# Work moved between the GpSimd and Vector queues (first normalisation, cross-attention weight residuals), and Tensor-queue work reordered at the attention and FFN stage ends

A Trainium2 kernel in raw Bass, reviewed for correctness before it was run.

## The reference

~~~python
import numpy as np
import jax
import jax.numpy as jnp
def _softmax(x, axis=-1):
    return jax.nn.softmax(x, axis=axis)
def _gelu(x):
    return jax.nn.gelu(x, approximate=True)
def _silu(x):
    return jax.nn.silu(x)
def _sigmoid(x):
    return jax.nn.sigmoid(x)
def _layernorm(x, axis=-1, eps=1e-05):
    m = jnp.mean(x, axis=axis, keepdims=True)
    v = jnp.var(x, axis=axis, keepdims=True)
    return (x - m) / jnp.sqrt(v + eps)
def _scatter_add(tgt, idx, src, axis=0):
    return tgt.at[idx].add(src)
def _segment_sum(src, seg, n):
    return jax.ops.segment_sum(src, seg, n)
kernel_name = 'mk_perceiver_d1_seqx_r2_772d72'
def setup_inputs(seed: int=0):
    np.random.seed(seed)
    _w = jnp.asarray
    def _rec_inputs():
        import jax
        import jax.numpy as jnp
        _rk = jax.random.key(seed)
        x = 7.22e-05 + 1 * jax.random.normal(jax.random.fold_in(_rk, 1), (16, 64, 1024), jnp.float32)
        _lenS = 64 - jax.random.randint(jax.random.fold_in(_rk, 7), (16,), 0, max(1, 64 // 4) + 1, jnp.int32)
        _lenS2 = 1601 - jax.random.randint(jax.random.fold_in(_rk, 8), (16,), 0, max(1, 1601 // 4) + 1, jnp.int32)
        _ctx_512P = jax.random.normal(jax.random.fold_in(_rk, 11), (16, 16, 256), jnp.float32)
        _ctx_512c = jax.random.dirichlet(jax.random.fold_in(_rk, 511), 0.3 * jnp.ones((16,), jnp.float32), (16, 1601))
        _ctx_512t = jnp.einsum('bsk,bkd->bsd', _ctx_512c, _ctx_512P)
        _ctx_512t = _ctx_512t * jax.lax.rsqrt(jnp.mean(jnp.square(_ctx_512t)) + 1e-12) * 0.953939
        ctx_512 = -0.000514642 + 1.00011 * (_ctx_512t + 0.3 * jax.random.normal(jax.random.fold_in(_rk, 611), (16, 1601, 256), jnp.float32))
        return (x, ctx_512)
    x, ctx_512 = _rec_inputs()
    def _L0_xattn_setup():
        import jax, jax.numpy as jnp
        import numpy as np
        B, S, H, NH, L = (2, 1024, 1024, 16, 256)
        HD = H // NH
        key = jax.random.key(seed)
        k1, k2, k3, k4, k5 = jax.random.split(key, 5)
        scale = 0.02
        return {'q': jax.random.normal(k1, (B, S, H), dtype=jnp.float32), 'latent_kv': jax.random.normal(k2, (B, S, L), dtype=jnp.float32), 'Wq': jax.random.normal(k3, (H, H), dtype=jnp.float32) * scale, 'Wkv_expand': jax.random.normal(k4, (2 * H, L), dtype=jnp.float32) * scale, 'Wout': jax.random.normal(k5, (H, H), dtype=jnp.float32) * scale}
    _L0_xattn_all = _L0_xattn_setup()
    _L0_xattn_in = {k: v for k, v in _L0_xattn_all.items() if k in ('Wq', 'Wkv_expand', 'Wout')}
    del _L0_xattn_all
    def _L0_attn_setup():
        import jax, jax.numpy as jnp
        import numpy as np
        IN_FEATURES = 1024
        HEAD_NUM = 64
        D = IN_FEATURES // HEAD_NUM
        SCALE = float(np.sqrt(D))
        key = jax.random.key(seed)
        ks = jax.random.split(key, 9)
        F = IN_FEATURES
        x = jax.random.normal(ks[0], (4, 512, F), dtype=jnp.float32)
        w = lambda k: jax.random.normal(k, (F, F), dtype=jnp.float32) * 0.02
        b = lambda k: jax.random.normal(k, (F,), dtype=jnp.float32) * 0.01
        return {'x': x, 'Wq': w(ks[1]), 'bq': b(ks[2]), 'Wk': w(ks[3]), 'bk': b(ks[4]), 'Wv': w(ks[5]), 'bv': b(ks[6]), 'Wo': w(ks[7]), 'bo': b(ks[8])}
    _L0_attn_all = _L0_attn_setup()
    _L0_attn_in = {k: v for k, v in _L0_attn_all.items() if k in ('Wq', 'bq', 'Wk', 'bk', 'Wv', 'bv', 'Wo', 'bo')}
    del _L0_attn_all
    def _L0_ffn_setup():
        import jax, jax.numpy as jnp
        import numpy as np
        key = jax.random.key(seed)
        k1, k2, k3, k4, k5 = jax.random.split(key, 5)
        B, L, H, N = (2, 1024, 1024, 4096)
        x = jax.random.normal(k1, (B, L, H), dtype=jnp.float32)
        W0 = jax.random.normal(k2, (N, H), dtype=jnp.float32) * (1.0 / np.sqrt(H))
        bias0 = jax.random.normal(k3, (N,), dtype=jnp.float32) * 0.02
        W1 = jax.random.normal(k4, (H, N), dtype=jnp.float32) * (1.0 / np.sqrt(N))
        bias1 = jax.random.normal(k5, (H,), dtype=jnp.float32) * 0.02
        return {'x': x, 'W0': W0, 'bias0': bias0, 'W1': W1, 'bias1': bias1}
    _L0_ffn_all = _L0_ffn_setup()
    _L0_ffn_in = {k: v for k, v in _L0_ffn_all.items() if k in ('W0', 'bias0', 'W1', 'bias1')}
    del _L0_ffn_all
    return {'x': x, 'ctx_512': ctx_512, 'L0_xattn_Wq': _L0_xattn_in['Wq'], 'L0_xattn_Wkv_expand': _L0_xattn_in['Wkv_expand'], 'L0_xattn_Wout': _L0_xattn_in['Wout'], 'L0_attn_Wq': _L0_attn_in['Wq'], 'L0_attn_bq': _L0_attn_in['bq'], 'L0_attn_Wk': _L0_attn_in['Wk'], 'L0_attn_bk': _L0_attn_in['bk'], 'L0_attn_Wv': _L0_attn_in['Wv'], 'L0_attn_bv': _L0_attn_in['bv'], 'L0_attn_Wo': _L0_attn_in['Wo'], 'L0_attn_bo': _L0_attn_in['bo'], 'L0_ffn_W0': _L0_ffn_in['W0'], 'L0_ffn_bias0': _L0_ffn_in['bias0'], 'L0_ffn_W1': _L0_ffn_in['W1'], 'L0_ffn_bias1': _L0_ffn_in['bias1']}
def reference(x, ctx_512, L0_xattn_Wq, L0_xattn_Wkv_expand, L0_xattn_Wout, L0_attn_Wq, L0_attn_bq, L0_attn_Wk, L0_attn_bk, L0_attn_Wv, L0_attn_bv, L0_attn_Wo, L0_attn_bo, L0_ffn_W0, L0_ffn_bias0, L0_ffn_W1, L0_ffn_bias1):
    import jax
    import jax.numpy as jnp
    def _L0_xattn_ref(q, latent_kv, Wq, Wkv_expand, Wout):
        import jax, jax.numpy as jnp
        import numpy as np
        B, S, H, NH, L = (2, 1024, 1024, 16, 256)
        HD = H // NH
        b, sq, _ = q.shape
        sk = latent_kv.shape[1]
        qp = q @ Wq.T
        kv = latent_kv @ Wkv_expand.T
        k, v = jnp.split(kv, 2, axis=-1)
        qh = qp.reshape(b, sq, NH, HD).transpose(0, 2, 1, 3)
        kh = k.reshape(b, sk, NH, HD).transpose(0, 2, 1, 3)
        vh = v.reshape(b, sk, NH, HD).transpose(0, 2, 1, 3)
        inv_sqrt_d = 1.0 / jnp.sqrt(jnp.float32(HD))
        scores = jnp.einsum('bhqd,bhkd->bhqk', qh, kh) * inv_sqrt_d
        causal = jnp.tril(jnp.ones((sq, sk), dtype=bool))
        scores = jnp.where(causal, scores, jnp.finfo(scores.dtype).min)
        attn = jax.nn.softmax(scores, axis=-1)
        out = jnp.einsum('bhqk,bhkd->bhqd', attn, vh)
        out = out.transpose(0, 2, 1, 3).reshape(b, sq, H)
        return out @ Wout.T
    def _L0_attn_ref(x, Wq, bq, Wk, bk, Wv, bv, Wo, bo):
        import jax, jax.numpy as jnp
        import numpy as np
        IN_FEATURES = 1024
        HEAD_NUM = 64
        D = IN_FEATURES // HEAD_NUM
        SCALE = float(np.sqrt(D))
        B, S, F = x.shape
        d = D
        h = F // d
        q = x @ Wq + bq
        k = x @ Wk + bk
        v = x @ Wv + bv
        def to_heads(t):
            return t.reshape(B, S, d, h).transpose(0, 2, 1, 3)
        q, k, v = (to_heads(q), to_heads(k), to_heads(v))
        scores = jnp.einsum('bdsh,bdth->bdst', q, k) / SCALE
        weights = jax.nn.softmax(scores, axis=-1)
        feats = jnp.einsum('bdst,bdth->bdsh', weights, v)
        feats = feats.transpose(0, 2, 1, 3).reshape(B, S, F)
        return feats @ Wo + bo
    def _L0_ffn_ref(x, W0, bias0, W1, bias1):
        import jax, jax.numpy as jnp
        import numpy as np
        B, L, H = x.shape
        X = x.reshape(-1, H).astype(jnp.float16)
        D = jnp.dot(X.astype(jnp.float32), W0.T) + bias0
        D = jax.nn.gelu(D, approximate=False).astype(jnp.float16)
        E = jnp.dot(D.astype(jnp.float32), W1.T) + bias1
        return E.astype(jnp.float16).reshape(B, L, H)
    x = x + _L0_xattn_ref(_layernorm(x, axis=-1), ctx_512, L0_xattn_Wq, L0_xattn_Wkv_expand, L0_xattn_Wout)
    x = x + _L0_attn_ref(_layernorm(x, axis=-1), L0_attn_Wq, L0_attn_bq, L0_attn_Wk, L0_attn_bk, L0_attn_Wv, L0_attn_bv, L0_attn_Wo, L0_attn_bo)
    x = x + _L0_ffn_ref(_layernorm(x, axis=-1), L0_ffn_W0, L0_ffn_bias0, L0_ffn_W1, L0_ffn_bias1)
    return x
_drawn_inputs = setup_inputs
def setup_inputs(seed=0):
    import zlib
    import numpy as np
    out = dict(_drawn_inputs(seed))
    spreads = {}
    factors = {'L0_xattn_Wq': 6.073,
     'L0_attn_bq': 64.0,
     'L0_attn_bk': 64.0,
     'L0_attn_bv': 8.0,
     'L0_attn_bo': 6.488,
     'L0_ffn_bias0': 5.492,
     'L0_ffn_bias1': 3.747}
    for name, (base, spread) in spreads.items():
        noise = np.random.default_rng([zlib.crc32(name.encode()), seed]).standard_normal(out[name].shape)
        drawn = base * np.exp(spread * noise) if base else spread * noise
        out[name] = jnp.asarray(drawn.astype(out[name].dtype))
    for name, factor in factors.items():
        out[name] = (out[name] * factor).astype(out[name].dtype)
    return out
~~~

## The kernel before

This version passed the check below.

Parts that the change does not touch are left out, as marked.

~~~python
from contextlib import ExitStack
import numpy as np
import concourse.bass as bass
from concourse import mybir
F32 = mybir.dt.float32
F32R = mybir.dt.float32r
F16 = mybir.dt.float16
ALU = mybir.AluOpType
ACT = mybir.ActivationFunctionType
AX = mybir.AxisListType
P = 128
BATCHES, SEQ, HIDDEN = 16, 64, 1024
CTX = 256
FFN = 4096
HEAD_DIM = 64
LN_EPS = 1e-5
MASKED = -3.0e38
KB = HIDDEN // P
CKB = CTX // P
PAIRS = HIDDEN // (2 * HEAD_DIM)
TOKENS = BATCHES * SEQ // 2
TT = TOKENS // P
HB = BATCHES // 2
FB = FFN // P
FKB = FB // KB
SLOTS = 4
STAGES = [("cross", 0), ("cross", 1), ("self", 0), ("self", 1), ("ffn", 0), ("ffn", 1)]
ATTN_STAGES = 4
O_BANKS = [j % 3 for j in range(KB)]
O_PER_BANK = [O_BANKS.count(b) for b in range(3)]
PRODUCTS = 3 * PAIRS + KB
T_USES = PAIRS + KB // 2
FFN_TILES = FB + KB * FKB
# ... lines 34 to 38 left out
    return products_before(i) + 3 * PAIRS + j
def bank_uses_before(i, b):
    attn = min(i, ATTN_STAGES) * (PAIRS + O_PER_BANK[b])
    return attn + (max(i - ATTN_STAGES, 0) * (FB + KB) // 2 if b < 2 else 0)
def pair_t_uses(i, p):
    return T_USES * i + p
def o_t_uses(i, j):
    return T_USES * i + PAIRS + j // 2
def ffn_t_uses(i, o):
    return T_USES * ATTN_STAGES + (i - ATTN_STAGES) * KB // 2 + o // 2
def ln_tiles(n, t):
    return TT * n + t
def xn_by_vector(n, t):
    return t // 2 if n == 0 else TT // 2 + TT * (n - 1) + t
def o_slot(kind, j):
    return ((2, 3, 0, 1) if kind == "cross" else (3, 0, 1, 2))[j % 4]
def slot_uses_before(i, s):
    n = 0
    for k in range(i):
        kind = STAGES[k][0]
        if kind == "cross":
            n += 2 + (PAIRS if s < 2 else 0)
        elif kind == "self":
            n += 2 + (PAIRS if s < 3 else 0)
        else:
            n += FFN_TILES // SLOTS
# ... lines 65 to 70 left out
def build(nc, x, ctxT, xWq, xWkv, xWo, sWq, sWk, sWv, sWo, fW, bq, bk, bv, bo, b0, b1, out):
    with ExitStack() as stack:
        def sb(name, shape, dt):
            return stack.enter_context(nc.sbuf_tensor(name, shape, dt))
        def psum(name, cols=512):
            return stack.enter_context(nc.psum_tensor(name, [P, cols], F32))
        def sem(name):
            return stack.enter_context(nc.semaphore(name))
# ... lines 79 to 128 left out
        t_full = [sem("t_full0"), sem("t_full1")]
        t_taken = [sem("t_taken0"), sem("t_taken1")]
        ln_full = [sem("ln_full0"), sem("ln_full1")]
        ln_hi = [sem("ln_hi0"), sem("ln_hi1")]
        ln_taken = [sem("ln_taken0"), sem("ln_taken1")]
        s_full, s_taken = sem("s_full"), sem("s_taken")
        av_full, av_taken = sem("av_full"), sem("av_taken")
        v_hi_done, pd_hi_done = sem("v_hi_done"), sem("pd_hi_done")
        at_hi_done = sem("at_hi_done")
        exp_done, probs_ready = sem("exp_done"), sem("probs_ready")
        soft_step, ln_step = sem("soft_step"), sem("ln_step")
        var_done, rstd_done, xn_done = sem("var_done"), sem("rstd_done"), sem("xn_done")
        xn_by_pool_done = sem("xn_by_pool_done")
        gel_done, hidden_done = sem("gel_done"), sem("hidden_done")
        e_done, res_done = sem("e_done"), sem("res_done")
        const_set, const_done = sem("const_set"), sem("const_done")
        pd_cleared = sem("pd_cleared")
        stored = sem("stored")
        START = 1
        def wait(eng, s, value):
            if not (isinstance(value, int) and value <= 0):
                eng.wait_ge(s, value)
        def pair_tiles(i):
            return [(0, 0), (1, 2)] if STAGES[i][0] == "cross" else [(0, 0), (1, 1), (2, 2)]
        def pair_source(i, p, s):
            if STAGES[i][0] == "cross":
                return (xWq, xWkv)[s][bass.ds(p, 1)]
            return (sWq, sWk, sWv)[s][bass.ds(p, 1)]
        def tile_cols(i, s, in_pairs=True):
            return 2 * CKB if in_pairs and STAGES[i][0] == "cross" and s == 1 else KB
        block = stack.enter_context(nc.Block())
        def after_pair(i, p, which):
            kind = STAGES[i][0]
            slots = {w: s for s, w in pair_tiles(i)}
# ... lines 163 to 194 left out
        def _(sp):
            def load(tile):
                if tile is None:
                    return
                s, use, src, blocks = tile
                sp.wait_ge(ready[s], use + START)
                sp.dma_start(raw[:, s, 0:blocks, :], src.rearrange("a p k f -> (a p) k f")).then_inc(landed[s], 16)
            def load_x(n):
                sp.dma_start(res[:, n // TT, n % TT, :], x[n]).then_inc(x_landed[n], 16)
            for n in range(TT):
                load_x(n)
# ... lines 206 to 248 left out
        def _(act):
# ... lines 250 to 265 left out
            def take_pair(i, p, *between):
                self_attn = STAGES[i][0] == "self"
                col = bass.ds(p, 1)
                act.wait_ge(products, pair_product(i, p, 0) + 1)
                round_tile(after_pair(i, p, 0), pair_product(i, p, 0) + 1)
                for step in between:
                    step()
                wait(act, s_full, PAIRS * i + p)
                evacuate(qT[:], pj[0][:], bq_sb[:, col] if self_attn else None).then_inc(pj_taken[0], 1)
                act.wait_ge(products, pair_product(i, p, 1) + 1)
                evacuate(kT[:], pj[1][:], bk_sb[:, col] if self_attn else None).then_inc(pj_taken[1], 1)
                round_tile(after_pair(i, p, 1), pair_product(i, p, 1) + 1)
                act.wait_ge(products, pair_product(i, p, 2) + 1)
                if not isinstance(p, int) or p > 0:
                    act.wait_ge(t_full[0], pair_t_uses(i, p))
                evacuate(vT[:], pj[2][:], bv_sb[:, col] if self_attn else None).then_inc(pj_taken[2], 1)
                round_tile(after_pair(i, p, 2), pair_product(i, p, 2) + 1)
            def exp_pair(i, p):
                scale = HEAD_DIM ** -0.5 if STAGES[i][0] == "cross" else 1.0 / 4.0
                act.wait_ge(s_taken, PAIRS * i + p + 1 + START)
                nc.scalar.activation(probs[:], probs[:], ACT.Exp, scale=scale).then_inc(exp_done, 1)
            def values_hi(i, p):
                wait(act, av_full, PAIRS * i + p)
                act.wait_ge(t_full[0], pair_t_uses(i, p) + 1)
                nc.scalar.activation(v_hi[:].rearrange("p t d -> p (t d)"), bank_t[0][:], ACT.Copy).then_inc(v_hi_done, 1)
# ... lines 291 to 303 left out
            def normalised(n, t):
                kind, half = STAGES[n]
                ffn = kind == "ffn"
                for g in range(2):
                    act.wait_ge(ln_full[g], ln_tiles(n, t) + 1)
                    dst = xn_hi[:, half, 4 * g:4 * g + 4, bass.ds(t * P, P)]
                    src = bank_t[g][:, 0:256].bitcast(F16) if ffn else bank_t[g][:]
# ... lines 311 to 319 left out
            for i in range(ATTN_STAGES):
# ... lines 321 to 323 left out
                for tile in early_o_tiles(i):
                    round_tile(tile, products_before(i))
                def pair_step(p, out_before=True, norm=False):
                    if norm:
                        normalised(i + 1, p - 2)
# ... lines 329 to 336 left out
                for p in range(2 + TT, PAIRS):
                    pair_step(p)
                attn_hi(i, PAIRS - 2)
                values_hi(i, PAIRS - 1)
                exp_pair(i, PAIRS - 1)
                probs_hi(i, PAIRS - 1)
                attn_hi(i, PAIRS - 1)
                for j in range(KB):
                    b = O_BANKS[j]
                    act.wait_ge(products, o_product(i, j) + 1)
                    act.wait_ge(t_full[j % 2], o_t_uses(i, j))
                    evacuate(o_T[j % 2][:], pj[b][:], bo_sb[:, j:j + 1] if STAGES[i][0] == "self" else None).then_inc(pj_taken[b], 1)
                    if i == 0 and j == 0:
                        round_ctx(1)
                    round_tile(after_o(i, j), o_product(i, j) + 1)
            for i in range(ATTN_STAGES, len(STAGES)):
                before = products_before(i)
                gelus = (i - ATTN_STAGES) * FB
                def gelu(j, s):
                    act.wait_ge(products, before + j + 1)
                    wait(act, hidden_done, gelus + j - 1)
                    nc.scalar.activation(gel[:, s % 2, :], pj[s % 2][:], ACT.Gelu, bias=b0_sb[:, bass.ds(j, 1)]).then_inc(gel_done, 1)
                def first_group():
                    for s in range(SLOTS):
                        gelu(s, s)
# ... lines 362 to 372 left out
                def take_out(o, b, tiles):
                    for s in range(SLOTS):
                        act.wait_ge(products, o * 4 + (before + FB + s + 1))
                        if s == SLOTS - 1:
                            act.wait_ge(t_full[b], ffn_t_uses(i, 0) + o_half(o, b))
# ... lines 378 to 384 left out
                for o in range(KB - 2, KB):
                    def o_half(o, b):
                        return o // 2
                    take_out(o, o % 2, [after_ffn(i, FB + 4 * o + s) for s in range(SLOTS)])
        def lower(engine, eng, tile):
            if tile is None:
                return
            s, use, _, blocks = tile
            eng.wait_ge(hi_done[s], use + 1)
            engine.tensor_tensor(w_lo[:, s, 0:blocks, :], raw[:, s, 0:blocks, :], w_hi[:, s, 0:blocks, :].bitcast(F32),
                                 ALU.subtract).then_inc(ready[s], 1)
        @block.gpsimd
        def _(pool):
            nc.gpsimd.memset(minus_half[:], -0.5).then_inc(const_set, 1)
            nc.gpsimd.memset(ident[:], 0.0).then_inc(const_set, 1)
            nc.gpsimd.memset(mask[:], 0.0).then_inc(const_set, 1)
            pool.wait_ge(const_set, 3)
            nc.gpsimd.affine_select(out=ident[:], in_=ident[:], compare_op=ALU.not_equal, fill=1.0, base=0,
                                    pattern=[[-1, P]], channel_multiplier=1).then_inc(const_set, 1)
            pool.wait_ge(const_set, 4)
            nc.gpsimd.tensor_copy(ident16[:], ident[:]).then_inc(const_done, 1)
            def lower_ctx(n):
                pool.wait_ge(ctx_hi_done, n + 1)
                nc.gpsimd.tensor_tensor(ctx_lo[:], ctx_raw[:], ctx_hi[:].bitcast(F32), ALU.subtract).then_inc(ctx_ready, 1)
            def inverse_root(n):
                pool.wait_ge(var_done, TT + n)
                nc.gpsimd.tensor_tensor(rstd[:], var_eps[:], minus_half[:], ALU.pow).then_inc(rstd_done, 1)
            for t in range(TT):
                pool.wait_ge(var_done, t + 1)
                nc.gpsimd.tensor_tensor(rstd[:, t:t + 1], var_eps[:, t:t + 1], minus_half[:, t:t + 1], ALU.pow).then_inc(rstd_done, 1)
                if t % 2 == 0:
                    pool.wait_ge(rstd_done, t + 1)
                    wait(pool, ln_full[1], t - 1)
                    nc.gpsimd.tensor_scalar(xn[:, 0, :], res[:, 0, t, :], mv[:, t, 0:1], rstd[:, t:t + 1],
                                            ALU.subtract, ALU.mult).then_inc(xn_by_pool_done, 1)
            lower(nc.gpsimd, pool, first_tile(0, 0))
            lower_ctx(0)
            lower(nc.gpsimd, pool, first_tile(0, 1))
            pool.wait_ge(ready[1], 1 + START)
            for h in range(2):
                part = slice(SEQ * h, SEQ * (h + 1))
                pool.wait_ge(const_done, 1 + h)
                nc.gpsimd.affine_select(out=mask[part], in_=mask[part], compare_op=ALU.is_ge, fill=MASKED, base=0,
                                        pattern=[[-1, SEQ]], channel_multiplier=1).then_inc(const_done, 1)
            pool.wait_ge(const_done, 3)
            nc.gpsimd.memset(pd_hi[:].bitcast(F32), 0.0).then_inc(pd_cleared, 1)
            nc.gpsimd.memset(pd_lo[:].bitcast(F32), 0.0).then_inc(pd_cleared, 1)
            for i in range(ATTN_STAGES):
                lower(nc.gpsimd, pool, after_pair(i, 0, 0))
                inverse_root(i + 1)
                for w in range(1, 3):
                    lower(nc.gpsimd, pool, after_pair(i, 0, w))
                for tile in early_o_tiles(i):
                    lower(nc.gpsimd, pool, tile)
                with pool.Fori(1, PAIRS - 1) as p:
                    for w in range(3):
                        lower(nc.gpsimd, pool, after_pair(i, p, w))
                for w in range(3):
                    lower(nc.gpsimd, pool, after_pair(i, PAIRS - 1, w))
                for j in range(KB):
                    if i == 0 and j == 0:
                        lower_ctx(1)
                    lower(nc.gpsimd, pool, after_o(i, j))
            lower(nc.gpsimd, pool, after_ffn(ATTN_STAGES, 0))
            inverse_root(ATTN_STAGES + 1)
            for s in range(1, SLOTS):
                lower(nc.gpsimd, pool, after_ffn(ATTN_STAGES, s))
        @block.vector
        def _(dve):
            ln_steps = 0
            def ordered(instruction):
                nonlocal ln_steps
                instruction.then_inc(ln_step, 1)
                ln_steps += 1
                dve.wait_ge(ln_step, ln_steps)
            def statistics(n, tiles):
                half = STAGES[n][1]
                for t in tiles:
                    if n < 2:
                        dve.wait_ge(x_landed[half * TT + t], 16)
                    for g in range(2):
                        last = nc.vector.bn_stats(stats[:, t, g, :], res[:, half, t, g * 512:(g + 1) * 512])
# ... lines 467 to 470 left out
                cols = slice(tiles[0], tiles[-1] + 1)
                nc.vector.tensor_scalar(var_eps[:, cols], mv[:, cols, 1], LN_EPS, None, ALU.add).then_inc(var_done, 1)
            def scale_tile(n, t, buffer):
                dve.wait_ge(rstd_done, t + 1 if n == 0 else TT + n)
                here = bass.ds(t, 1)
                nc.vector.tensor_scalar(buffer, res[:, STAGES[n][1], here, :].rearrange("p a f -> p (a f)"),
                                        mv[:, here, 0], rstd[:, here], ALU.subtract, ALU.mult).then_inc(xn_done, 1)
            def norm_lo(n, t):
                kind, half = STAGES[n]
                if kind == "ffn":
                    return
                for g in range(2):
                    dve.wait_ge(ln_hi[g], ln_tiles(n, t) + 1)
                    cols = (slice(None), slice(4 * g, 4 * g + 4), bass.ds(t * P, P))
                    nc.vector.tensor_tensor(xn_lo[half][cols], bank_t[g][:].rearrange("p (k t) -> p k t", k=4),
                                            xn_hi[:, half][cols].bitcast(F32), ALU.subtract).then_inc(ln_taken[g], 1)
            def by_batch(ap):
                return ap.unsqueeze(2).to_broadcast([P, HB, SEQ])
            def softmax(i, p, *between):
# ... lines 490 to 492 left out
                scores = bank_s[:].rearrange("p (b k) -> p b k", b=HB)
                dve.wait_ge(s_full, n + 1)
                dve.wait_ge(t_full[1], t_uses)
                if not self_attn:
                    if isinstance(n, int) and n == 0:
                        dve.wait_ge(const_done, 3)
                    nc.vector.tensor_tensor(probs[:], scores, mask[:].unsqueeze(1).to_broadcast([P, HB, SEQ]),
                                            ALU.add).then_inc(soft_step, 1)
                    dve.wait_ge(soft_step, soft_steps(i, p, 1))
                    scores = probs[:]
                k = 0 if self_attn else 1
                nc.vector.tensor_reduce(row_max[:], scores, AX.X, ALU.max).then_inc(soft_step, 1)
                dve.wait_ge(soft_step, soft_steps(i, p, k + 1))
                nc.vector.tensor_tensor(probs[:], scores, by_batch(row_max[:]), ALU.subtract).then_inc(s_taken, 1)
                for step in between:
                    step()
                dve.wait_ge(exp_done, n + 1)
                nc.vector.tensor_reduce(row_sum[:], probs[:], AX.X, ALU.add).then_inc(soft_step, 1)
                dve.wait_ge(soft_step, soft_steps(i, p, k + 2))
                nc.vector.reciprocal(row_inv[:], row_sum[:]).then_inc(soft_step, 1)
                dve.wait_ge(soft_step, soft_steps(i, p, k + 3))
                nc.vector.tensor_tensor(probs[:], probs[:], by_batch(row_inv[:]), ALU.mult).then_inc(probs_ready, 1)
            def values_lo(i, p):
                dve.wait_ge(v_hi_done, PAIRS * i + p + 1)
                nc.vector.tensor_tensor(v_lo[:].rearrange("p t d -> p (t d)"), bank_t[0][:],
                                        v_hi[:].rearrange("p t d -> p (t d)").bitcast(F32), ALU.subtract).then_inc(t_taken[0], 1)
            def probs_lo(i, p):
                for b in range(2):
                    rows = slice(SEQ * b, SEQ * (b + 1))
                    dve.wait_ge(pd_hi_done, (PAIRS * i + p) * 2 + (b + 1))
                    last = nc.vector.tensor_tensor(pd_lo[rows, :, :, b, :],
                                                   bank_t[1][rows].rearrange("p (t h q) -> p t h q", t=TT, h=2),
                                                   pd_hi[rows, :, :, b, :].bitcast(F32), ALU.subtract)
                last.then_inc(t_taken[1], 1)
            def attn_lo(i, p):
                at = bass.ds(p, 1)
                for h in range(2):
                    head = slice(HEAD_DIM * h, HEAD_DIM * (h + 1))
                    dve.wait_ge(at_hi_done, (PAIRS * i + p) * 2 + (h + 1))
                    last = nc.vector.tensor_tensor(at_lo[head, at, :].rearrange("p a (t q) -> p (a t) q", t=TT),
                                                   bank_av[head].rearrange("p (t h q) -> p t h q", t=TT, h=2)[:, :, h, :],
                                                   at_hi[head, at, :].rearrange("p a (t q) -> p (a t) q", t=TT).bitcast(F32),
                                                   ALU.subtract)
                last.then_inc(av_taken, 1)
            def soft_steps(i, p, k):
                per = {"cross": 4, "self": 3}
                before = sum(per[STAGES[n][0]] * PAIRS for n in range(i))
                return p * per[STAGES[i][0]] + (before + k)
            statistics(0, [0])
            statistics(0, [1])
            statistics(0, [2])
            scale_tile(0, 1, xn[:, 1, :])
            statistics(0, [3])
            norm_lo(0, 0)
            dve.wait_ge(ln_full[1], 2)
            scale_tile(0, 3, xn[:, 1, :])
            for t in range(1, TT):
                norm_lo(0, t)
            for i in range(ATTN_STAGES):
                half = STAGES[i][1]
                statistics(i + 1, range(TT))
                one_tile = xn[:, 0, 0:HIDDEN // 2].bitcast(F16) if STAGES[i + 1][0] == "ffn" else xn[:, 0, :]
                def attend(p, scale_next, norm=False):
                    if norm:
                        norm_lo(i + 1, p - 1)
                    softmax(i, p, lambda: values_lo(i, p))
                    if not isinstance(p, int) or p > 0:
                        attn_lo(i, p - 1)
                    if scale_next:
                        scale_tile(i + 1, p, one_tile)
                    probs_lo(i, p)
                attend(0, True)
                with dve.Fori(1, TT) as p:
                    attend(p, True, norm=True)
                attend(TT, False, norm=True)
                with dve.Fori(TT + 1, PAIRS) as p:
                    attend(p, False)
                attn_lo(i, PAIRS - 1)
                for j in range(KB):
                    g = j % 2
                    dve.wait_ge(t_full[g], o_t_uses(i, j) + 1)
                    here = res[:, half, :, j * P:(j + 1) * P]
                    nc.vector.tensor_tensor(here, here, bank_t[g][:].rearrange("p (t f) -> p t f", t=TT),
                                            ALU.add).then_inc(t_taken[g], 1)
                for g in range(2):
                    dve.wait_ge(t_taken[g], o_t_uses(i, KB - 1) + 1)
            for i in range(ATTN_STAGES, len(STAGES)):
                half = STAGES[i][1]
                gelus = (i - ATTN_STAGES) * FB
                def copy_hidden(j, s):
                    dve.wait_ge(gel_done, gelus + j + 1)
                    nc.vector.tensor_copy(hidden[:, bass.ds(j, 1), :].rearrange("p a t -> p (a t)"), gel[:, s % 2, :]).then_inc(hidden_done, 1)
                if i == ATTN_STAGES:
                    statistics(i + 1, range(TT))
# ... lines 587 to 596 left out
                def add_out(o, b, half_o):
                    dve.wait_ge(t_full[b], half_o + (ffn_t_uses(i, 0) + 1))
                    here = res[:, half, :, bass.ds(o * P, P)]
                    nc.vector.tensor_tensor(here, here, bank_t[b][:, 0:256].bitcast(F16).rearrange("p (t f) -> p t f", t=TT),
# ... lines 601 to 617 left out
        def _(pe):
            for s in [*ready, *pj_taken, s_taken, av_taken]:
                pe.sem_inc(s, START)
            pe.wait_ge(const_done, 1)
            def accumulate(bank, terms, start=True, stop=True):
                for n, (lhs, rhs) in enumerate(terms):
                    last = nc.tensor.matmul(bank[:], lhs, rhs, start=start and n == 0, stop=stop and n == len(terms) - 1)
# ... lines 625 to 630 left out
            def tile_ready(s, use):
                pe.wait_ge(ready[s], use + 1 + START)
            def project(i, p, which, *between):
                kind, half = STAGES[i]
                pe.wait_ge(pj_taken[which], bank_uses_before(i, which) + p + START)
                s = which if kind == "self" else min(which, 1)
                if which == 0 or kind == "self" or which == 1:
# ... lines 638 to 643 left out
                for n, (first, end) in enumerate(zip(cuts, cuts[1:])):
                    if n:
                        between[n - 1][1]()
                    if first < end:
                        terms = list(exact(s, blocks[first:end], hi[:, first:end], lo[:, first:end]))
                        last = accumulate(pj[which], terms, start=first == 0, stop=end == len(blocks))
                last.then_inc(products, 1)
            def scores_inputs(i, p):
                n = PAIRS * i + p
                pe.wait_ge(pj_taken[0], bank_uses_before(i, 0) + p + 1 + START)
                pe.wait_ge(pj_taken[1], bank_uses_before(i, 1) + p + 1 + START)
                pe.wait_ge(s_taken, n + START)
            def scores():
                for b in range(HB):
# ... lines 658 to 661 left out
                last.then_inc(s_full, 1)
            def transpose_v(i, p, normed=False):
                if normed:
                    for g in range(2):
                        pe.wait_ge(ln_taken[g], ln_tiles(i + 1, p))
                pe.wait_ge(pj_taken[2], bank_uses_before(i, 2) + p + 1 + START)
                pe.wait_ge(t_taken[0], pair_t_uses(i, p))
                for t in range(TT):
# ... lines 670 to 680 left out
            def weigh_values(i, p):
                if isinstance(i, int) and i == 0 and isinstance(p, int):
                    pe.wait_ge(pd_cleared, 2)
                pe.wait_ge(t_taken[0], pair_t_uses(i, p) + 1)
                pe.wait_ge(t_taken[1], pair_t_uses(i, p) + 1)
                pe.wait_ge(av_taken, PAIRS * i + p + START)
                for t in range(TT):
                    terms = [(v[:, t, :], pd[:, t].rearrange("p h b q -> p (h b q)"))
                             for v, pd in ((v_hi, pd_hi), (v_hi, pd_lo), (v_lo, pd_hi))]
                    last = accumulate(bank_av[:, t * 2 * P:(t + 1) * 2 * P], terms)
                last.then_inc(av_full, 1)
            def normalised(n, t, tile):
                ffn = STAGES[n][0] == "ffn"
                if n == 0 and t % 2 == 0:
                    pe.wait_ge(xn_by_pool_done, t // 2 + 1)
                else:
                    pe.wait_ge(xn_done, xn_by_vector(n, t) + 1)
                for g in range(2):
                    for k in range(4):
                        cols = slice((4 * g + k) * P, (4 * g + k + 1) * P)
                        dst = bank_t[g][:, 0:256].bitcast(F16) if ffn else bank_t[g]
                        if k == 0:
                            wait(pe, ln_taken[g], ln_tiles(n, t))
                            if 0 < n <= ATTN_STAGES:
                                pe.wait_ge(t_taken[g], pair_t_uses(n - 1, t) + 1)
                            elif n:
                                pe.wait_ge(t_taken[g], ffn_t_uses(ATTN_STAGES, 0))
                        last = nc.tensor.transpose(dst[:, k * P:(k + 1) * P], tile[:, cols], (ident16 if ffn else ident)[:])
                    last.then_inc(ln_full[g], 1)
            def xn_is_ready(i):
                for g in range(2):
                    pe.wait_ge(ln_taken[g], ln_tiles(i + 1, 0))
            for t in range(TT):
                normalised(0, t, xn[:, t % 2, :])
            finish = None
            for i in range(ATTN_STAGES):
# ... lines 717 to 724 left out
                probs_at = 0 if kind == "cross" else KB // 2
                def pair_step(p, values_before=True, norm=False):
                    if norm:
                        normalised(i + 1, p - 2, one_tile)
                    def attend():
                        scores()
                        if values_before:
# ... lines 732 to 740 left out
                    pair_step(p)
                last = PAIRS - 1
                def o_part(j, blocks, start, stop):
                    s, b = o_slot(kind, j), O_BANKS[j]
                    if start:
                        pe.wait_ge(pj_taken[b], bank_uses_before(i, b) + PAIRS + j // 3 + START)
                        tile_ready(s, o_slot_use(i, j))
                    terms = list(exact(s, blocks, at_hi[:, blocks.start:blocks.stop], at_lo[:, blocks.start:blocks.stop]))
                    return accumulate(pj[b], terms, start, stop)
                def open_tiles(*parts):
                    for j, first, end in parts:
                        o_part(j, range(first, end), first == 0, False)
                scores_inputs(i, last)
                scores()
                weigh_values(i, last - 1)
                transpose_v(i, last)
                pe.wait_ge(av_taken, PAIRS * i + last - 1 + START)
                open_tiles((0, 0, 6), (1, 0, 2))
                transpose_probs(i, last)
                pe.wait_ge(av_taken, PAIRS * i + last + START)
                open_tiles((1, 2, 7), (0, 6, 7))
                weigh_values(i, last)
                open_tiles((2, 0, 7))
                pe.wait_ge(av_taken, PAIRS * i + last + 1 + START)
                def transpose_o(j, i=i):
                    g, b = j % 2, O_BANKS[j]
                    pe.wait_ge(pj_taken[b], bank_uses_before(i, b) + PAIRS + j // 3 + 1 + START)
                    pe.wait_ge(t_taken[g], o_t_uses(i, j))
                    for t in range(TT):
                        cols = slice(t * P, (t + 1) * P)
                        done = nc.tensor.transpose(bank_t[g][:, cols], o_T[g][:, cols], ident[:])
                    done.then_inc(t_full[g], 1)
                for j in range(KB):
                    if j < 3:
                        o_part(j, range(KB - 1, KB), False, True).then_inc(products, 1)
                    else:
                        o_part(j, range(0, KB), True, True).then_inc(products, 1)
                    if j:
                        transpose_o(j - 1)
                def finish(transpose_o=transpose_o):
                    transpose_o(KB - 1)
            for i in range(ATTN_STAGES, len(STAGES)):
                half = STAGES[i][1]
                n = i - ATTN_STAGES
                bank_base = bank_uses_before(i, 0)
                xn_is_ready(i)
                def ffn_up(g, after=None):
                    for s in range(SLOTS):
                        b = s % 2
                        if s >= 2:
                            pe.wait_ge(gel_done, g * 4 + (n * FB + s - 1))
                        elif isinstance(g, int) and g == 0:
                            if n == 0:
                                pe.wait_ge(pj_taken[b], bank_base + START)
                            else:
                                pe.wait_ge(e_done, n * KB)
                        else:
                            pe.wait_ge(gel_done, g * 4 + (n * FB + s - 1))
                        tile_ready(s, slot_uses_before(i, s) + g)
                        terms = [(w[:, s, k, :], xn_hi[:, half, k, :]) for k in range(KB) for w in (w_hi, w_lo)]
                        accumulate(pj[b], terms).then_inc(products, 1)
                        if after:
                            after(s)
                def ffn_down(o, b, before=None):
                    if isinstance(o, int) and o < 2:
                        pe.wait_ge(gel_done, (n + 1) * FB)
                        pe.wait_ge(hidden_done, (n + 1) * FB)
                    else:
                        pe.wait_ge(e_done, o + (n * KB - 1))
                    for s in range(SLOTS):
                        tile_ready(s, o + (slot_uses_before(i, s) + FB // 4))
                        terms = [(w[:, s, k, :], hidden[:, s * KB + k, :]) for k in range(KB) for w in (w_hi, w_lo)]
                        accumulate(pj[b], terms, start=s == 0, stop=s == SLOTS - 1).then_inc(products, 1)
                        if s == 0 and before is not None:
                            transpose_e(before, 1 - b)
                def transpose_e(o, b):
                    pe.wait_ge(e_done, o + (n * KB + 1))
                    if isinstance(o, int) and n * KB + o < 2:
                        pe.wait_ge(ln_taken[b], ln_tiles(i + 2, 0))
                    else:
                        pe.wait_ge(res_done, o + (n * KB - 1))
                    bank16 = bank_t[b][:, 0:256].bitcast(F16)
                    for t in range(TT):
                        cols = slice(t * P, (t + 1) * P)
                        done = nc.tensor.transpose(bank16[:, cols], e_T[:, b, cols], ident16[:])
                    done.then_inc(t_full[b], 1)
                if i == ATTN_STAGES:
                    ffn_up(0, lambda s: s == 0 and finish())
                    ffn_up(1, lambda s: normalised(i + 1, s, ffn_tiles[:, s, :]))
                else:
                    ffn_up(0)
                with pe.Fori(2 if i == ATTN_STAGES else 1, FB // 4) as g:
                    ffn_up(g)
                ffn_down(0, 0)
                ffn_down(1, 1, 0)
                with pe.Fori(1, KB // 2) as g:
                    ffn_down(g * 2, 0, g * 2 - 1)
                    ffn_down(g * 2 + 1, 1, g * 2)
                transpose_e(KB - 1, 1)
def weight_tiles(w, out_blocks, in_blocks):
    return w.reshape(out_blocks, P, in_blocks, P).transpose(0, 3, 2, 1)
def kernel(x, ctx_512, L0_xattn_Wq, L0_xattn_Wkv_expand, L0_xattn_Wout, L0_attn_Wq, L0_attn_bq, L0_attn_Wk,
           L0_attn_bk, L0_attn_Wv, L0_attn_bv, L0_attn_Wo, L0_attn_bo, L0_ffn_W0, L0_ffn_bias0, L0_ffn_W1,
           L0_ffn_bias1):
    from concourse import bacc
    from concourse.bass_utils import run_bass_kernel_spmd
    def columns(b):
        return np.asarray(b).reshape(-1, P).T
    wkv = np.asarray(L0_xattn_Wkv_expand)
    kv = [weight_tiles(wkv[n * HIDDEN:(n + 1) * HIDDEN], PAIRS, CKB) for n in range(2)]
    ctx = np.asarray(ctx_512)[:, :SEQ, :].reshape(2, TOKENS, CKB, P).transpose(0, 3, 2, 1)
# ... lines 852 to 868 left out
    args = [nc.dram_tensor(n, a.shape, F32, kind="ExternalInput").ap() for n, a in ins.items()]
    out = nc.dram_tensor("out", (2, TT, P, HIDDEN), F32, kind="ExternalOutput").ap()
# ... lines 871 to 874 left out
~~~

## The change

The change evens out engine load. The Vector engine now normalises all four tiles of the first layer norm, and during the cross stages it lowers the slot-0 weight tiles, so GpSimd has less on its queue. The Tensor engine starts the first output-projection tile before the last pair's scores. It also begins the FFN down projection as soon as the needed bank and hidden blocks are ready, and runs the last FFN transpose of one half behind the first product of the next. The second context's rounding moves from output tile 0 to output tile 4, off the busiest moment.

~~~diff
--- before.py
+++ after.py
@@ -47,10 +47,8 @@
 def ffn_t_uses(i, o):
     return T_USES * ATTN_STAGES + (i - ATTN_STAGES) * KB // 2 + o // 2
 def ln_tiles(n, t):
     return TT * n + t
-def xn_by_vector(n, t):
-    return t // 2 if n == 0 else TT // 2 + TT * (n - 1) + t
 def o_slot(kind, j):
     return ((2, 3, 0, 1) if kind == "cross" else (3, 0, 1, 2))[j % 4]
 def slot_uses_before(i, s):
     n = 0
@@ -137,9 +135,8 @@
         at_hi_done = sem("at_hi_done")
         exp_done, probs_ready = sem("exp_done"), sem("probs_ready")
         soft_step, ln_step = sem("soft_step"), sem("ln_step")
         var_done, rstd_done, xn_done = sem("var_done"), sem("rstd_done"), sem("xn_done")
-        xn_by_pool_done = sem("xn_by_pool_done")
         gel_done, hidden_done = sem("gel_done"), sem("hidden_done")
         e_done, res_done = sem("e_done"), sem("res_done")
         const_set, const_done = sem("const_set"), sem("const_done")
         pd_cleared = sem("pd_cleared")
@@ -345,9 +342,9 @@
                     b = O_BANKS[j]
                     act.wait_ge(products, o_product(i, j) + 1)
                     act.wait_ge(t_full[j % 2], o_t_uses(i, j))
                     evacuate(o_T[j % 2][:], pj[b][:], bo_sb[:, j:j + 1] if STAGES[i][0] == "self" else None).then_inc(pj_taken[b], 1)
-                    if i == 0 and j == 0:
+                    if i == 0 and j == KB // 2:
                         round_ctx(1)
                     round_tile(after_o(i, j), o_product(i, j) + 1)
             for i in range(ATTN_STAGES, len(STAGES)):
                 before = products_before(i)
@@ -411,13 +408,8 @@
                 nc.gpsimd.tensor_tensor(rstd[:], var_eps[:], minus_half[:], ALU.pow).then_inc(rstd_done, 1)
             for t in range(TT):
                 pool.wait_ge(var_done, t + 1)
                 nc.gpsimd.tensor_tensor(rstd[:, t:t + 1], var_eps[:, t:t + 1], minus_half[:, t:t + 1], ALU.pow).then_inc(rstd_done, 1)
-                if t % 2 == 0:
-                    pool.wait_ge(rstd_done, t + 1)
-                    wait(pool, ln_full[1], t - 1)
-                    nc.gpsimd.tensor_scalar(xn[:, 0, :], res[:, 0, t, :], mv[:, t, 0:1], rstd[:, t:t + 1],
-                                            ALU.subtract, ALU.mult).then_inc(xn_by_pool_done, 1)
             lower(nc.gpsimd, pool, first_tile(0, 0))
             lower_ctx(0)
             lower(nc.gpsimd, pool, first_tile(0, 1))
             pool.wait_ge(ready[1], 1 + START)
@@ -429,21 +421,23 @@
             pool.wait_ge(const_done, 3)
             nc.gpsimd.memset(pd_hi[:].bitcast(F32), 0.0).then_inc(pd_cleared, 1)
             nc.gpsimd.memset(pd_lo[:].bitcast(F32), 0.0).then_inc(pd_cleared, 1)
             for i in range(ATTN_STAGES):
-                lower(nc.gpsimd, pool, after_pair(i, 0, 0))
+                pool_tiles = range(1, 3) if STAGES[i][0] == "cross" else range(3)
+                if 0 in pool_tiles:
+                    lower(nc.gpsimd, pool, after_pair(i, 0, 0))
                 inverse_root(i + 1)
                 for w in range(1, 3):
                     lower(nc.gpsimd, pool, after_pair(i, 0, w))
                 for tile in early_o_tiles(i):
                     lower(nc.gpsimd, pool, tile)
                 with pool.Fori(1, PAIRS - 1) as p:
-                    for w in range(3):
+                    for w in pool_tiles:
                         lower(nc.gpsimd, pool, after_pair(i, p, w))
-                for w in range(3):
+                for w in pool_tiles:
                     lower(nc.gpsimd, pool, after_pair(i, PAIRS - 1, w))
                 for j in range(KB):
-                    if i == 0 and j == 0:
+                    if i == 0 and j == KB // 2:
                         lower_ctx(1)
                     lower(nc.gpsimd, pool, after_o(i, j))
             lower(nc.gpsimd, pool, after_ffn(ATTN_STAGES, 0))
             inverse_root(ATTN_STAGES + 1)
@@ -539,35 +533,42 @@
                 before = sum(per[STAGES[n][0]] * PAIRS for n in range(i))
                 return p * per[STAGES[i][0]] + (before + k)
             statistics(0, [0])
             statistics(0, [1])
+            scale_tile(0, 0, xn[:, 0, :])
             statistics(0, [2])
             scale_tile(0, 1, xn[:, 1, :])
+            norm_lo(0, 0)
             statistics(0, [3])
-            norm_lo(0, 0)
-            dve.wait_ge(ln_full[1], 2)
-            scale_tile(0, 3, xn[:, 1, :])
-            for t in range(1, TT):
-                norm_lo(0, t)
+            for t in range(2, TT):
+                dve.wait_ge(ln_full[1], t - 1)
+                scale_tile(0, t, xn[:, t % 2, :])
+                norm_lo(0, t - 1)
+            norm_lo(0, TT - 1)
             for i in range(ATTN_STAGES):
                 half = STAGES[i][1]
                 statistics(i + 1, range(TT))
                 one_tile = xn[:, 0, 0:HIDDEN // 2].bitcast(F16) if STAGES[i + 1][0] == "ffn" else xn[:, 0, :]
-                def attend(p, scale_next, norm=False):
+                cross = STAGES[i][0] == "cross"
+                if cross:
+                    lower(nc.vector, dve, after_pair(i, 0, 0))
+                def attend(p, scale_next=False, norm=False):
                     if norm:
                         norm_lo(i + 1, p - 1)
                     softmax(i, p, lambda: values_lo(i, p))
                     if not isinstance(p, int) or p > 0:
                         attn_lo(i, p - 1)
                     if scale_next:
                         scale_tile(i + 1, p, one_tile)
+                    if cross and not (isinstance(p, int) and p == PAIRS - 1):
+                        lower(nc.vector, dve, after_pair(i, p + 1, 0))
                     probs_lo(i, p)
-                attend(0, True)
+                attend(0, scale_next=True)
                 with dve.Fori(1, TT) as p:
-                    attend(p, True, norm=True)
-                attend(TT, False, norm=True)
-                with dve.Fori(TT + 1, PAIRS) as p:
-                    attend(p, False)
+                    attend(p, scale_next=True, norm=True)
+                attend(TT, norm=True)
+                for p in range(TT + 1, PAIRS):
+                    attend(p)
                 attn_lo(i, PAIRS - 1)
                 for j in range(KB):
                     g = j % 2
                     dve.wait_ge(t_full[g], o_t_uses(i, j) + 1)
@@ -690,12 +691,9 @@
                     last = accumulate(bank_av[:, t * 2 * P:(t + 1) * 2 * P], terms)
                 last.then_inc(av_full, 1)
             def normalised(n, t, tile):
                 ffn = STAGES[n][0] == "ffn"
-                if n == 0 and t % 2 == 0:
-                    pe.wait_ge(xn_by_pool_done, t // 2 + 1)
-                else:
-                    pe.wait_ge(xn_done, xn_by_vector(n, t) + 1)
+                pe.wait_ge(xn_done, ln_tiles(n, t) + 1)
                 for g in range(2):
                     for k in range(4):
                         cols = slice((4 * g + k) * P, (4 * g + k + 1) * P)
                         dst = bank_t[g][:, 0:256].bitcast(F16) if ffn else bank_t[g]
@@ -749,19 +747,21 @@
                     return accumulate(pj[b], terms, start, stop)
                 def open_tiles(*parts):
                     for j, first, end in parts:
                         o_part(j, range(first, end), first == 0, False)
+                opened = (KB - 1, KB // 2, KB // 2)
+                pe.wait_ge(av_taken, PAIRS * i + last - 1 + START)
                 scores_inputs(i, last)
+                open_tiles((0, 0, 2))
                 scores()
                 weigh_values(i, last - 1)
                 transpose_v(i, last)
-                pe.wait_ge(av_taken, PAIRS * i + last - 1 + START)
-                open_tiles((0, 0, 6), (1, 0, 2))
+                open_tiles((0, 2, 6), (1, 0, 2))
                 transpose_probs(i, last)
                 pe.wait_ge(av_taken, PAIRS * i + last + START)
-                open_tiles((1, 2, 7), (0, 6, 7))
+                open_tiles((0, 6, opened[0]), (1, 2, opened[1]))
                 weigh_values(i, last)
-                open_tiles((2, 0, 7))
+                open_tiles((2, 0, opened[2]))
                 pe.wait_ge(av_taken, PAIRS * i + last + 1 + START)
                 def transpose_o(j, i=i):
                     g, b = j % 2, O_BANKS[j]
                     pe.wait_ge(pj_taken[b], bank_uses_before(i, b) + PAIRS + j // 3 + 1 + START)
@@ -771,9 +771,9 @@
                         done = nc.tensor.transpose(bank_t[g][:, cols], o_T[g][:, cols], ident[:])
                     done.then_inc(t_full[g], 1)
                 for j in range(KB):
                     if j < 3:
-                        o_part(j, range(KB - 1, KB), False, True).then_inc(products, 1)
+                        o_part(j, range(opened[j], KB), False, True).then_inc(products, 1)
                     else:
                         o_part(j, range(0, KB), True, True).then_inc(products, 1)
                     if j:
                         transpose_o(j - 1)
@@ -802,19 +802,20 @@
                         if after:
                             after(s)
                 def ffn_down(o, b, before=None):
                     if isinstance(o, int) and o < 2:
-                        pe.wait_ge(gel_done, (n + 1) * FB)
-                        pe.wait_ge(hidden_done, (n + 1) * FB)
+                        pe.wait_ge(gel_done, n * FB + FB - 1 + o)
                     else:
                         pe.wait_ge(e_done, o + (n * KB - 1))
                     for s in range(SLOTS):
+                        if isinstance(o, int) and o == 0:
+                            pe.wait_ge(hidden_done, n * FB + KB * (s + 1))
                         tile_ready(s, o + (slot_uses_before(i, s) + FB // 4))
                         terms = [(w[:, s, k, :], hidden[:, s * KB + k, :]) for k in range(KB) for w in (w_hi, w_lo)]
                         accumulate(pj[b], terms, start=s == 0, stop=s == SLOTS - 1).then_inc(products, 1)
                         if s == 0 and before is not None:
                             transpose_e(before, 1 - b)
-                def transpose_e(o, b):
+                def transpose_e(o, b, n=n, i=i):
                     pe.wait_ge(e_done, o + (n * KB + 1))
                     if isinstance(o, int) and n * KB + o < 2:
                         pe.wait_ge(ln_taken[b], ln_tiles(i + 2, 0))
                     else:
@@ -827,17 +828,19 @@
                 if i == ATTN_STAGES:
                     ffn_up(0, lambda s: s == 0 and finish())
                     ffn_up(1, lambda s: normalised(i + 1, s, ffn_tiles[:, s, :]))
                 else:
-                    ffn_up(0)
+                    ffn_up(0, lambda s: s == 0 and finish())
                 with pe.Fori(2 if i == ATTN_STAGES else 1, FB // 4) as g:
                     ffn_up(g)
                 ffn_down(0, 0)
                 ffn_down(1, 1, 0)
                 with pe.Fori(1, KB // 2) as g:
                     ffn_down(g * 2, 0, g * 2 - 1)
                     ffn_down(g * 2 + 1, 1, g * 2)
-                transpose_e(KB - 1, 1)
+                def finish(transpose_e=transpose_e):
+                    transpose_e(KB - 1, 1)
+            finish()
 def weight_tiles(w, out_blocks, in_blocks):
     return w.reshape(out_blocks, P, in_blocks, P).transpose(0, 3, 2, 1)
 def kernel(x, ctx_512, L0_xattn_Wq, L0_xattn_Wkv_expand, L0_xattn_Wout, L0_attn_Wq, L0_attn_bq, L0_attn_Wk,
            L0_attn_bk, L0_attn_Wv, L0_attn_bv, L0_attn_Wo, L0_attn_bo, L0_ffn_W0, L0_ffn_bias0, L0_ffn_W1,
~~~

## The check

The check is the build for the chip, then a run in the instruction-level simulator with its race detector on. The run must end, and the outputs must be finite and agree with the reference within bounds. The ways it can end:

A. it passes
B. a data race: two accesses to the same memory (SBUF, PSUM or DRAM) that nothing orders, a PSUM bank conflict among them
C. a semaphore race: a wait that different increments can meet, or an increment or clear that is not ordered with a wait and can change what the wait sees
D. deadlock or hang: instructions wait on each other for ever, whether the build finds the cycle, the simulator stops, or the run times out
E. NaN or inf turns up in an output or on the way
F. wrong values: finite, but they differ from the reference by more than the check allows
G. a read of memory that was never written or still holds another tile's data, or an access out of bounds
H. the build refuses the kernel: no space, an operand or instruction that the hardware rules do not allow, or a check of the builder such as low-precision accumulation
I. the chip stops the program with an error

## The review, before the run

Constants: `PAIRS`=8, `TT`=4, `KB`=8, `FB`=32.

**Shared `ready[0]` (highest risk).** In cross stages DVE lowers `after_pair(i, 0..7, 0)`. One comes before `attend(0)`, and `attend(p)` does p+1 for p=0..6. The `PAIRS - 1` guard stops a ninth. Pool's `pool_tiles = range(1, 3)` drops exactly those eight. `first_tile` and the `after_o` tiles stay on Pool, so a cross stage still gives slot 0 its 10 uses.

Increments from the two engines cannot swap. `load` waits `ready[s] >= use + START`, then come `landed`, rounding, `hi_done`, and only then the next `lower`. The same chain orders `raw` and `w_lo`. PE's reads of the old tile finish before ACT rounds, since rounding follows `pair_product(i, p, 0) + 1`.

**Deadlock from DVE's in-order queue.** `attend(p)` lowers the tile for pair p+2, which needs product (p+1, 0). By then DVE has passed `softmax(p)` and `attn_lo(p-1)`, whose inputs come from PE's step p+1. That step needs `probs_lo(p-1)` and `values_lo(p-1)`, both already issued. It does not need `probs_lo(p)`, which follows the lower. PE's step p+2 waits for this tile before scores(p+1), and DVE needs scores(p+1) only in `attend(p+1)`. The lower before `attend(0)` plays the same role for pair 1. In the `Fori`, p+1 stays in 2..4, so the symbolic path never meets the last-pair case.

**First layer norm.** `xn_done` now counts 4 per norm, so `ln_tiles(n, t) + 1` is exact: 1..4 for n=0 and 21..24 for n=5. Tile 2 reuses `xn[:, 0]` after `ln_full[1] >= 1`, tile 3 reuses `xn[:, 1]` after 2. `scale_tile(0, t)` waits `rstd_done >= t+1`. DVE waits for `rstd_done` 4 before `statistics(1)` rewrites `var_eps`. `norm_lo(0, 0)` ahead of `statistics(0, [3])` needs only tile 0's chain.

**Context 1.** ACT and Pool both move to j=4, each ahead of `after_o(0, 4)`. Stage 0's key/value products are long finished, and stage 1 reads the context later.

**Output tiles.** The `av_taken` wait of `last - 1 + START` covers blocks 0..5 and now precedes `open_tiles((0, 0, 2))`. It depends on `attn_lo(5)` in `attend(6)`, which does not need scores(7). Tile 0 covers 0–2, 2–6, 6–7, then 7–8. Tile 1 covers 0–2, 2–4, then 4–8. Tile 2 covers 0–4, then 4–8. Every block is summed once, with one start and one stop per bank. Block 6 is read after the `last + START` wait, block 7 after `last + 1 + START`. Cross tile 2 sits in slot 0, lowered by DVE in `attend(6)` before `probs_lo(6)`, so PE can reach it.

**FFN down.** For o=0, `gel_done >= n*32 + 31` means tile 30, the last user of `pj[0]`, is evacuated. For o=1, 32 covers tile 31 in `pj[1]`. Reads of `hidden[:, s*KB + k]` wait for `n*32 + 8*(s+1)`, ending at all 32, so o=1 needs nothing more.

**Deferred `finish`.** `transpose_e` binds `n` and `i` as defaults, so the late call for half 0 waits `e_done >= 8` and `res_done >= 6`. Product 0 of stage 5 already waits `e_done >= 8`. ACT's next write of `e_T[1]` waits for `t_full[1]` including this transpose. The stage-4 lambda calls the attention `finish` before it is rebound, and the trailing `finish()` covers stage 5.

Least trusted: this deferral. DVE's `add_out(7)` now waits on stage 5's product 0, so DVE must lower `after_ffn(4, 60)` before that add, and SP must load that tile before any store that waits on the add. Both sequences are omitted. Product 60 precedes transpose 7 in the old order too, so lowering and loading first is the natural order.

Numerics: the terms are the same and so are the dtypes. `hidden` is read in blocks disjoint from those still being written.

Chances: A 86%, B 3%, C 2%, D 5%, E 0.5%, F 1.5%, G 0.5%, H 1%, I 0.5%.

Forecast: A.

## The result

The version passed the check.

## Which parts matter

Each of these was run through the same check:

- the change without its part at lines 775 to 811 (from `o_part(j, range(KB - 1, KB), False, True).then_inc(products, 1)`) of the kernel before: gave wrong values ("output 0 (16, 64, 1024): relative error 5.020e-02 (under 2e-2 is asked for); farthest at (2, 0, 186): 1.0046625137329102 for 1.560736060142517")

## Why

The full change passed. One run with a part left out failed, and it points at the output-tile bookkeeping.

**Opened blocks.** `opened = (KB - 1, KB // 2, KB // 2)` is (7, 4, 4). Tile 0 sums blocks 0–1, 2–5 and 6, and the closing loop adds block 7. Tiles 1 and 2 stop after block 3, and `o_part(j, range(opened[j], KB), False, True)` adds 4–7. Each block enters once. The tiles use banks 0, 1 and 2, so three open groups do not share a bank.

The run without lines 775 to 811 restores `range(KB - 1, KB)` in the closing loop while the opening calls stay short. Tiles 1 and 2 then lose blocks 4, 5 and 6. It gave wrong values at relative error 5.020e-02, farthest at column 186, which lies in output tile 1 (columns 128–255). The same part also restores the old `ffn_down` waits. Those ask for all 32 gelus and all 32 copies at once, so they are stricter and cannot spoil a value. That run therefore does not test whether the new, weaker waits are needed or sufficient.

**FFN down waits.** With n=0 and o=0, `gel_done` must reach 31. Tile 30 is the last gelu that reads `pj[0]`, so its bank is free. With o=1 the value is 32, which covers tile 31 in `pj[1]`. Group s reads `hidden` blocks up to 8s+7, and `pe.wait_ge(hidden_done, n * FB + KB * (s + 1))` asks for exactly 8(s+1) copies of that half. Through `wait(act, hidden_done, gelus + j - 1)`, the 31 gelus already imply 29 copies.

**Deferred transpose.** `def transpose_e(o, b, n=n, i=i)` fixes both indices when stage 4 defines it. The late call for half 0 waits for `e_done` 8 and `res_done` 6. Without the defaults, the call inside stage 5 would read n=1 and wait for `e_done` 16. Counts 9 to 16 come from down products that PE issues later in its own queue, so PE would wait for work behind itself (not run).

**Shared `ready[0]`.** In cross stages, the lower before `attend(0)` plus those in `attend(0)` to `attend(6)` make eight on DVE. Pool's `range(1, 3)` drops the same eight. Pool and DVE now both increment this semaphore in a cross stage. Their order is fixed because `sp.wait_ge(ready[s], use + START)` gates the next load, and each lower needs `hi_done[s]` for that load. Leaving w=0 in Pool's list would count the tile twice (not run).

**First layer norm.** DVE writes all four tiles, so `xn_done` counts four per norm and `ln_tiles(n, t) + 1` matches: 1 to 4 for norm 0. `dve.wait_ge(ln_full[1], t - 1)` keeps tiles 2 and 3 from overwriting an `xn` buffer that PE is still transposing. Keeping `xn_by_vector` would have left the counts short of the new increments, letting PE read early (not run).

**Last pair.** The early `av_taken` wait is `PAIRS * i + last - 1 + START`, which means six `attn_lo` calls of this stage are done. That covers blocks 0–5, so opening blocks 0 and 1 before `scores()` is ordered.

The evidence does not settle each reordering alone. `after_pair`, parts of the DVE FFN loop and the SP load order are left out above, so their side rests on the pass.

## On a chip

The pass shows ordering and values in the simulator, and nothing shown gives a time or a value from a chip. The "SBUF — State Buffer" page of the Trainium skill says a Vector instruction with two SBUF inputs contends with a GpSimd instruction that reads SBUF. The cross-stage `lower` on DVE has that form, so any gain from moving it remains to be measured.

## The review in hindsight

The forecast was right, and most of its support came from counting. The step "Tile 0 covers 0–2, 2–6, 6–7, then 7–8. Tile 1 covers 0–2, 2–4, then 4–8. Tile 2 covers 0–4, then 4–8" matched opening calls to closing calls. The run with that closing line reverted, along with the `ffn_down` waits, failed with wrong values, which fits this agreement being needed.

The `ready[0]` step was equally sound: it counted eight lowers on each side and closed the two-incrementer question with the load, round, lower chain.

The review named the deferred `finish` as least trusted and checked the default arguments and the values 8 and 6. It did not say what those defaults prevent: a late-bound n would make PE wait for `e_done` 16. Its remaining doubt, the order of the omitted DVE and SP sequences, rested on their natural order and could not be closed from the code above.

## What to carry to other kernels

When an accumulation is split into early and late parts, list the blocks of every output tile over both parts and check that each appears exactly once. In the run above, changing one end without the other gave finite but wrong values, and no race or hang was reported. The PSUM page of the Trainium skill warns of a related mistake, in two accumulation groups that share a bank and quadrant, which also shows up as wrong results and not as an error.
